# A change to a kernel

A Trainium2 kernel in Tile for eight cores. Each change is traced through the code before it is run; then its result is given, and at the end why.

## The inputs

From the reference program:

~~~python
kernel_name = 'mk_sandwich_d1_jaxref_r8_baf5f8'
~~~

The reference program's inputs, by name, type and shape, before any split over the cores:

~~~text
L0_attn_x: bfloat16 [4, 1024, 128]
L0_attn_w_qkv: bfloat16 [384, 128]
L0_attn_w_out: bfloat16 [128, 128]
L0_attn_sorf_signs: bfloat16 [16, 4, 3, 64]
L0_attn_sorf_scales: bfloat16 [16, 4, 64]
L0_ffn_gate_w: bfloat16 [8, 128]
L0_ffn_gate_b: bfloat16 [8]
L0_ffn_w1: bfloat16 [8, 128, 512]
L0_ffn_b1: bfloat16 [8, 512]
L0_ffn_w2: bfloat16 [8, 512, 128]
L0_ffn_b2: bfloat16 [8, 128]
~~~

## The kernel

This version passes the check below.

~~~python
import numpy as np
import ml_dtypes
import concourse.bass as bass
import concourse.tile as tile
from concourse import mybir
from concourse.libnrt import (
    PhysicalAddress,
    get_dma_mask_from_physical,
    logical_to_physical_core_id,
)
F32 = mybir.dt.float32
BF16 = mybir.dt.bfloat16
ACT = mybir.ActivationFunctionType
OP = mybir.AluOpType
AX = mybir.AxisListType
POOL = mybir.EngineType.Pool
NT = 512
NJ = 4
NH = 16
HD = 8
NM = 32
NE = 8
def input_shard_spec():
    return {"L0_attn_x": (("core_a", "core_b"), "hbm", None)}
def _hadamard(n):
    h = np.array([[1.0]])
    while h.shape[0] < n:
        h = np.block([[h, h], [h, -h]])
    return h
def _consts():
    packs = []
    for group in (_const_a(), _const_b()):
        cols, parts, off = {}, [], 0
        for name, arr in group:
            full = np.zeros((128, arr.shape[1]), np.float32)
            full[: arr.shape[0]] = arr
            cols[name] = (off, arr.shape[1], arr.shape[0])
            off += arr.shape[1]
            parts.append(full)
        packs.append((cols, np.concatenate(parts, axis=1).astype(ml_dtypes.bfloat16)))
    return packs
def _const_a():
    return [("ident", np.eye(128)), ("center", np.eye(128) - 1.0 / 128)]
def _const_b():
    h64 = _hadamard(64)
    e16 = np.zeros((NH, 128))
    e16[np.arange(128) // HD, np.arange(128)] = 1.0
    hmask = np.zeros((128, NH))
    hmask[np.arange(128), np.arange(128) // HD] = 1.0
    smask = np.zeros((128, 4, 9))
    for p in range(128):
        smask[p, p // NM, :] = 1.0
    return [
        ("e16", e16),
        ("h64", h64),
        ("h8rep", np.tile(h64[:, :HD], (1, NH))),
        ("hmask", hmask),
        ("hmaskS", hmask / 4096.0),
        ("smask", np.tile(smask.reshape(128, 36), (1, 4))),
    ]
def _rope():
    freqs = 10000.0 ** (-np.arange(0, HD, 2, dtype=np.float64) / HD)
    out = np.zeros((2, 128, 2, NT), np.float32)
    j, p = np.meshgrid(np.arange(NJ), np.arange(128), indexing="ij")
    sign = np.where(np.arange(128) % 2 == 0, -1.0, 1.0)[:, None]
    for half in range(2):
        pos = np.maximum(half * NT + 4 * p.ravel() + j.ravel() - 1, 0)
        d = np.arange(128) % HD
        ang = freqs[d // 2][:, None] * pos[None, :]
        out[half, :, 0] = np.cos(ang)
        out[half, :, 1] = sign * np.sin(ang)
    return out.reshape(2, 128, 2 * NT).astype(ml_dtypes.bfloat16)
def _route(arm, rank):
    base = arm.logical - arm.logical % 8
    src = arm.pa.phys
    dst = logical_to_physical_core_id(base + rank, arm.node_id_4, trn_type="TRN2")
    pa = PhysicalAddress.from_phys(dst)
    return pa.pnc, pa.rid, get_dma_mask_from_physical(src, dst)
STAGES = (
    [(e, 0, 2) for e in range(8)]
    + [(e, 2, 2) for e in range(6)]
    + [(6, 2, 1), (7, 2, 1), (6, 3, 1), (7, 3, 1)]
)
def kernel(tc, ins, outs):
    nc = tc.nc
    x_d = ins["L0_attn_x"]
    out_d = outs[0]
    (colsA, packA), (colsB, packB) = _consts()
    packA_d = nc.inline_tensor(packA, name="cpacka")
    packB_d = nc.inline_tensor(packB, name="cpackb")
    rope_d = nc.inline_tensor(_rope(), name="ropetab")
    zrow_d = nc.inline_tensor(np.zeros((1, NE * 512), ml_dtypes.bfloat16), name="zrow")
    with (
        tc.sbuf_pool(name="w", bufs=1) as wp,
        tc.sbuf_pool(name="s", bufs=1) as sp,
        tc.sbuf_pool(name="h", bufs=8) as hp,
        tc.psum_pool(name="ps", bufs=8) as pp,
        tc.manual_schedule(
            engines={POOL, mybir.EngineType.PE, mybir.EngineType.Activation, mybir.EngineType.DVE}
        ),
    ):
        def sb(shape, dt, name):
            return sp.tile(shape, dt, name=name)
        def ps(shape, dt=F32, name="b"):
            return pp.tile(shape, dt, name=name, tag="b")
        srx = wp.tile([128, 2, 144], BF16, name="srx")
        gbuf = wp.tile([128, 8, 256], BF16, name="gbuf")
        grow = [wp.tile([64, 8, 256], BF16, name=f"grow{j}") for j in range(2)]
        with tc.collective(
            replica_groups=[list(range(8))], shared_outs=[srx[:], gbuf[:], grow[0][:], grow[1][:]], sems=4
        ) as cc:
            wkv = wp.tile([128, 2, 128], BF16, name="wkv")
            nc.scalar.dma_start(
                out=wkv[:], in_=ins["L0_attn_w_qkv"][128:384, :].rearrange("(t o) e -> o t e", t=2)
            )
            cstA = wp.tile([128, packA.shape[1]], BF16, name="cstA")
            nc.sync.dma_start(out=cstA[:], in_=packA_d[:, :])
            x_sb = wp.tile([128, NJ, 128], BF16, name="x_sb")
            nc.sync.dma_start(
                out=x_sb[:],
                in_=x_d.rearrange("c l e -> (c l) e").rearrange("(p j) e -> p j e", j=NJ),
            )
            sg = wp.tile([NH, 192], BF16, name="sg")
            nc.scalar.dma_start(
                out=sg[:],
                in_=ins["L0_attn_sorf_signs"][:, 0, :, :].rearrange("h k p -> h (k p)"),
            )
            cstB = wp.tile([128, packB.shape[1]], BF16, name="cstB")
            nc.scalar.dma_start(out=cstB[:], in_=packB_d[:, :])
            gx = wp.tile([128, NM], BF16, name="gx")
            nc.gpsimd.dma_start(
                out=gx[:],
                in_=ins["L0_attn_sorf_scales"][:, 0:1, 0:NM].broadcast_to([NH, HD, NM]),
            )
            s1b = wp.tile([128, 1], BF16, name="s1b")
            nc.gpsimd.dma_start(
                out=s1b[:], in_=ins["L0_attn_sorf_signs"][:, 0, 0:1, 0:HD].rearrange("h o d -> h d o")
            )
            half = nc.sync.partition_id() % 2
            rope = wp.tile([128, 2, NT], BF16, name="rope")
            nc.sync.dma_start(
                out=rope[:].rearrange("p a t -> p (a t)"),
                in_=rope_d[bass.ds(half, 1), :, :].rearrange("o p t -> (o p) t"),
            )
            wq = wp.tile([128, 128], BF16, name="wq")
            nc.sync.dma_start(out=wq[:], in_=ins["L0_attn_w_qkv"][0:128, :])
            wo = wp.tile([128, 128], BF16, name="wo")
            nc.sync.dma_start(out=wo[:], in_=ins["L0_attn_w_out"][:, :])
            gw = wp.tile([NE, 128], BF16, name="gw")
            nc.sync.dma_start(out=gw[:], in_=ins["L0_ffn_gate_w"][:, :])
            gbc = wp.tile([NE, 1], BF16, name="gbc")
            nc.sync.dma_start(out=gbc[:], in_=ins["L0_ffn_gate_b"].rearrange("(e o) -> e o", o=1))
            b2r = wp.tile([128, 256], BF16, name="b2r")
            nc.gpsimd.memset(b2r[:], 0.0)
            for i in range(2):
                nc.sync.dma_start(
                    out=b2r[NE * i : NE * i + NE, 128 * i : 128 * i + 128], in_=ins["L0_ffn_b2"][:, :]
                )
            wl = wp.tile([128, NE, 512], BF16, name="wl")
            w1 = [wp.tile([128, 2, 512], BF16, name=f"w1_{i}") for i in range(4)]
            w2 = [wp.tile([128, 2, 4, 128], BF16, name=f"w2_{i}") for i in range(4)]
            for i in range(4):
                e2 = slice(2 * i, 2 * i + 2)
                nc.sync.dma_start(
                    out=w1[i][0:127], in_=ins["L0_ffn_w1"][e2, 0:127, :].rearrange("e d h -> d e h")
                )
                nc.sync.dma_start(out=w1[i][127:128], in_=ins["L0_ffn_b1"][e2, :].unsqueeze(0))
                if i == 0:
                    nc.sync.dma_start(
                        out=wl[127:128], in_=zrow_d[:, :].rearrange("o (e h) -> o e h", e=NE)
                    )
                if i % 2 == 0:
                    e4 = slice(2 * i, 2 * i + 4)
                    nc.sync.dma_start(
                        out=wl[0:127, e4, :],
                        in_=ins["L0_ffn_w1"][e4, 127:128, :].rearrange("e o h -> o e h").broadcast_to([127, 4, 512]),
                    )
            def fold(e, engine):
                w = w1[e // 2][:, e % 2, :]
                engine.tensor_tensor(w, w, wl[:, e, :], op=OP.subtract)
            def C(name):
                tile_, cols = (cstA, colsA) if name in colsA else (cstB, colsB)
                o, n, r = cols[name]
                return tile_[0:r, o : o + n]
            ident = C("ident")
            zero = sb([128, NT], BF16, "zero")
            nc.vector.memset(zero[:], 0.0)
            def spin(n):
                pz = ps([128, NT])
                for _ in range(n):
                    nc.tensor.matmul(pz[:], lhsT=zero[:, 0:128], rhs=zero[:], start=True, stop=True)
            spin(6)
            eps = sb([128, 1], F32, "eps")
            nc.gpsimd.memset(eps[:], 1e-5)
            nc.scalar.preload_act_table_set("natural_log_exp_and_others")
            mhalf = sb([128, NJ], F32, "mhalf")
            nc.gpsimd.memset(mhalf[:], -0.5)
            identf = sb([128, 128], F32, "identf")
            nc.gpsimd.tensor_copy(identf[:], ident)
            def inv_sqrt(out, var, **bias):
                nc.scalar.activation(out, var, ACT.Ln, **bias)
                nc.scalar.activation(out, out, ACT.Exp, scale=-0.5)
            def rstd(var, n, name):
                ve = sb([128, n], F32, name + "_ve")
                nc.vector.tensor_scalar(ve[:], var, 1e-5, None, op0=OP.add)
                r = sb([128, n], F32, name)
                nc.gpsimd.tensor_tensor(r[:], ve[:], mhalf[:, 0:n], op=OP.pow)
                return r
            pt = ps([128, 2, 128], BF16)
            for t in range(2):
                nc.tensor.transpose(pt[:, t, :], wkv[:, t, :], ident)
            wT = sb([128, 2, 128], BF16, "wT")
            nc.scalar.copy(wT[:], pt[:])
            px = ps([128, NJ, 128], BF16)
            for j in range(NJ):
                nc.tensor.transpose(px[:, j, :], x_sb[:, j, :], ident)
            def swapped(out, w):
                wp_ = w.rearrange("p (i two) -> p i two", two=2)
                op_ = out.rearrange("p (i two) -> p i two", two=2)
                for two in range(2):
                    nc.tensor.matmul(
                        op_[:, :, two], lhsT=C("center"), rhs=wp_[:, :, 1 - two], start=True, stop=True
                    )
            psg = ps([64, 2, 128])
            for t in range(2):
                nc.tensor.matmul(
                    psg[:, t, :], lhsT=sg[:, 64 * (t + 1) : 64 * (t + 2)], rhs=C("e16"), start=True, stop=True
                )
            pc = ps([128, 256])
            nc.tensor.matmul(
                pc[:], lhsT=C("center"), rhs=wT[:].rearrange("p t o -> p (t o)"), start=True, stop=True
            )
            psw = ps([128, 128])
            swapped(psw[:], wT[:, 0, :])
            st = sb([128, NJ, 6], F32, "st")
            mv = sb([128, NJ, 2], F32, "mv")
            for j in range(NJ):
                nc.vector.bn_stats(st[:, j, :], x_sb[:, j, :])
            xT = sb([128, NJ, 128], BF16, "xT")
            nc.scalar.copy(xT[:], px[:])
            for j in range(NJ):
                nc.vector.bn_aggr(mv[:, j, :], st[:, j, :])
            wch = sb([128, 256], BF16, "wch")
            nc.scalar.copy(wch[:], pc[:])
            wsw = sb([128, 128], BF16, "wsw")
            nc.scalar.copy(wsw[:], psw[:])
            xTf = xT[:].rearrange("p j t -> p (j t)")
            r1 = sb([128, NJ], F32, "r1")
            inv_sqrt(r1[:], mv[:, :, 1], bias=eps[:])
            a1 = sb([64, 128], BF16, "a1")
            nc.vector.tensor_tensor(a1[:], psg[:, 0, :], C("h8rep"), op=OP.mult)
            s3x = sb([64, 128], F32, "s3x")
            nc.vector.tensor_copy(s3x[:], psg[:, 1, :])
            vxe = sb([128, NJ], F32, "vxe")
            gs = sb([128, NM], BF16, "gs")
            nc.gpsimd.tensor_tensor(gs[:], gx[:], s1b[:].broadcast_to([128, NM]), op=OP.mult)
            gm = sb([128, NH, NM], BF16, "gm")
            nc.gpsimd.tensor_tensor(
                gm[:],
                C("hmaskS").unsqueeze(2).broadcast_to([128, NH, NM]),
                gs[:].unsqueeze(1).broadcast_to([128, NH, NM]),
                op=OP.mult,
            )
            dg = sb([128, NJ, 128], BF16, "dg")
            nc.gpsimd.tensor_tensor(
                dg[:],
                ident.unsqueeze(1).broadcast_to([128, NJ, 128]),
                r1[:].unsqueeze(2).broadcast_to([128, NJ, 128]),
                op=OP.mult,
            )
            def rotate(out, src, h):
                c = slice(256 * h, 256 * h + 256)
                nc.vector.tensor_tensor(out[:], src[:], rope[:, :, c], op=OP.mult)
            pb = ps([64, 128])
            nc.tensor.matmul(pb[:], lhsT=C("h64"), rhs=a1[:], start=True, stop=True)
            wcl = sb([128, 256], BF16, "wcl")
            nc.vector.tensor_tensor(wcl[:], pc[:], wch[:], op=OP.subtract)
            a2 = sb([64, 128], BF16, "a2")
            nc.vector.tensor_tensor(a2[:], pb[:], s3x[:], op=OP.mult)
            pk_ = [ps([128, 2, 256]) for _ in range(2)]
            kt = [sb([128, 2, 256], BF16, f"kt{h}") for h in range(2)]
            for h in range(2):
                c = slice(256 * h, 256 * h + 256)
                nc.tensor.matmul(pk_[h][:, 0, :], lhsT=wch[:, 0:128], rhs=xTf[:, c], start=True, stop=True)
                nc.tensor.matmul(pk_[h][:, 1, :], lhsT=wsw[:], rhs=xTf[:, c], start=True, stop=True)
            ptq = ps([128, 128], BF16)
            nc.tensor.transpose(ptq[:], wq[:], ident)
            wqT = sb([128, 128], BF16, "wqT")
            nc.scalar.copy(wqT[:], ptq[:])
            pcm = ps([128, NH, NM])
            nc.tensor.matmul(
                pcm[:], lhsT=a2[:], rhs=C("h64")[:, 0:NM].unsqueeze(1).broadcast_to([64, NH, NM]), start=True, stop=True
            )
            rotate(kt[0], pk_[0], 0)
            wbd = sb([128, NH, NM], BF16, "wbd")
            nc.vector.tensor_tensor(wbd[:], pcm[:], gm[:], op=OP.mult)
            wbdf = wbd[:].rearrange("p h m -> p (h m)")
            pkv = [ps([128, 2, 256]) for _ in range(2)]
            ksq = sb([128, NJ, 128], F32, "ksq")
            for jj in range(2):
                for n, ww in enumerate((wch, wcl)):
                    for i in range(2):
                        nc.tensor.matmul(
                            pkv[jj][:, i, :], lhsT=xT[:, 2 * jj + i, :], rhs=ww[:],
                            start=(n == 0 and i == 0), stop=(n == 1 and i == 1),
                        )
                for i in range(2):
                    j = 2 * jj + i
                    nc.scalar.activation(
                        ksq[:, j, :], pkv[jj][:, i, 0:128], ACT.Square, scale=r1[:, j : j + 1]
                    )
            pqw = ps([128, 2, 128])
            wqh = sb([128, 2, 128], BF16, "wqh")
            nc.gpsimd.tensor_scalar(vxe[:], mv[:, :, 1], 1e-5, None, op0=OP.add)
            xc = sb([128, NJ, 128], F32, "xc")
            nc.gpsimd.tensor_tensor(
                xc[:], x_sb[:], mv[:, :, 0:1].broadcast_to([128, NJ, 128]), op=OP.subtract
            )
            kphi = sb([128, NJ, NT], BF16, "kphi")
            nraw = sb([128, NJ, NH], F32, "nraw")
            enk = sb([128, NJ, NH], F32, "enk")
            wv = sb([128, NJ, NH], F32, "wv")
            vext = sb([128, NJ, NH, 9], F32, "vext")
            vhi = sb([128, NJ, 144], BF16, "vhi")
            vlo = sb([128, NJ, 144], BF16, "vlo")
            vf = vext[:].rearrange("p j h c -> p j (h c)")
            def norm_sum(jj):
                sl = slice(2 * jj, 2 * jj + 2)
                nc.vector.tensor_reduce(
                    nraw[:, sl, :],
                    ksq[:, sl, :].rearrange("p j (h d) -> p j h d", d=HD),
                    axis=AX.X,
                    op=OP.add,
                )
            def norm_exp(jj):
                sl = slice(2 * jj, 2 * jj + 2)
                nc.scalar.activation(enk[:, sl, :], nraw[:, sl, :], ACT.Exp, scale=-0.5)
                nc.gpsimd.tensor_copy(vext[:, sl, :, 8], enk[:, sl, :])
            def value_weight(jj):
                sl = slice(2 * jj, 2 * jj + 2)
                nc.vector.tensor_tensor(
                    wv[:, sl, :], enk[:, sl, :], r1[:, sl].unsqueeze(2).broadcast_to([128, 2, NH]), op=OP.mult
                )
            def value_half(jj):
                sl = slice(2 * jj, 2 * jj + 2)
                nc.vector.tensor_tensor(
                    vext[:, sl, :, 0:8],
                    pkv[jj][:, :, 128:256].rearrange("p j (h d) -> p j h d", d=HD),
                    wv[:, sl, :].unsqueeze(3).broadcast_to([128, 2, NH, HD]),
                    op=OP.mult,
                )
            def value_split(jj, engine):
                sl = slice(2 * jj, 2 * jj + 2)
                engine.tensor_copy(vhi[:, sl, :], vf[:, sl, :])
                engine.tensor_tensor(vlo[:, sl, :], vf[:, sl, :], vhi[:, sl, :], op=OP.subtract)
            def kfeat(j):
                pk = ps([128, NT])
                c = slice(128 * (j % 2), 128 * (j % 2) + 128)
                for n in range(2):
                    nc.tensor.matmul(
                        pk[:], lhsT=kt[j // 2][:, n, c], rhs=wbdf, start=(n == 0), stop=(n == 1)
                    )
                nc.scalar.activation(kphi[:, j, :], pk[:], ACT.Exp, scale=r1[:, j : j + 1])
            kfeat(0)
            rotate(kt[1], pk_[1], 1)
            norm_sum(0)
            norm_sum(1)
            norm_exp(0)
            norm_exp(1)
            kfeat(1)
            nc.tensor.matmul(pqw[:, 0, :], lhsT=C("center"), rhs=wqT[:], start=True, stop=True)
            swapped(pqw[:, 1, :], wqT[:])
            nc.vector.tensor_copy(wqh[:], pqw[:])
            pxn = ps([128, NJ, 128])
            for j in range(NJ):
                nc.tensor.matmul(pxn[:, j, :], lhsT=x_sb[:, j, :], rhs=dg[:, j, :], start=True, stop=True)
            value_weight(0)
            value_weight(1)
            value_half(0)
            value_split(0, nc.gpsimd)
            value_half(1)
            value_split(1, nc.vector)
            xnT = sb([128, NT], BF16, "xnT")
            def xn_copy(h):
                nc.scalar.copy(
                    xnT[:, 256 * h : 256 * h + 256], pxn[:, 2 * h : 2 * h + 2, :].rearrange("p j t -> p (j t)")
                )
            xn_copy(0)
            kfeat(2)
            kfeat(3)
            xn_copy(1)
            pwo = ps([128, 128])
            nc.tensor.matmul(pwo[:], lhsT=wo[:], rhs=C("center"), start=True, stop=True)
            woT = sb([128, 128], F32, "woT")
            pq, qt, qsq = [], [], []
            def q_rows(h):
                pq.append(ps([128, 2, 256]))
                qt.append(sb([128, 2, 256], BF16, f"qt{h}"))
                qsq.append(sb([128, 256], BF16, f"qsq{h}"))
                for n in range(2):
                    nc.tensor.matmul(
                        pq[h][:, n, :], lhsT=wqh[:, n, :], rhs=xnT[:, 256 * h : 256 * h + 256], start=True, stop=True
                    )
            q_rows(0)
            pS = ps([128, 4, 36])
            order = [(0, 0), (1, 0), (2, 0), (0, 1), (1, 1), (2, 1), (3, 0), (3, 1)]
            for j, n in order:
                for hb in range(4):
                    nc.tensor.matmul(
                        pS[:, hb, :],
                        lhsT=kphi[:, j, hb * 128 : (hb + 1) * 128],
                        rhs=(vhi, vlo)[n][:, j, hb * 36 : (hb + 1) * 36],
                        start=((j, n) == order[0] and hb == 0),
                        stop=((j, n) == order[-1] and hb == 3),
                    )
            rotate(qt[0], pq[0], 0)
            nc.scalar.activation(qsq[0][:], pq[0][:, 0, :], ACT.Square)
            sme = sb([128, 2, 144], BF16, "sme")
            sloc = sb([128, 144], F32, "sloc")
            pSf = pS[:].rearrange("p a b -> p (a b)")
            nc.vector.tensor_tensor(sme[:, 0, :], pSf, C("smask"), op=OP.mult)
            nc.vector.tensor_tensor(sloc[:], pSf, C("smask"), op=OP.mult)
            nc.vector.tensor_tensor(sme[:, 1, :], sloc[:], sme[:, 0, :], op=OP.subtract)
            fold(0, nc.gpsimd)
            for arm in tc.SwitchCoreId([POOL], n=128):
                pid_, rid_, mask_ = _route(arm, (arm.logical % 8) ^ 1)
                cc.remote_dma(
                    srx[:], sme[:], remote_sem=cc.sems[0], pid=pid_, routing_id=rid_, dma_engine_mask=mask_
                )
                cc.wait_inc(cc.sems[0], bin(mask_).count("1"), acquire=[srx[:]])
            H = range(2)
            qphi = sb([128, 4, NT], BF16, "qphi")
            po = [None, None]
            def qfeat(h, g):
                c = slice(256 * h, 256 * h + 256)
                pk = ps([128, 2, 256])
                for q in range(2):
                    hb = 2 * g + q
                    for n in range(2):
                        nc.tensor.matmul(
                            pk[:, q, :], lhsT=wbdf[:, hb * 128 : (hb + 1) * 128], rhs=qt[h][:, n, :],
                            start=(q == 0 and n == 0), stop=(q == 1 and n == 1),
                        )
                nc.scalar.activation(qphi[:, 2 * g : 2 * g + 2, c], pk[:], ACT.Exp)
            def omat(h, src, blocks=range(4)):
                for hb in blocks:
                    for i in range(2):
                        j = 2 * h + i
                        for n in range(2):
                            po_started.setdefault(h, 0)
                            po_started[h] += 1
                            nc.tensor.matmul(
                                po[h][:, i, hb * 4 : hb * 4 + 4, :],
                                lhsT=qphi[:, hb, j * 128 : (j + 1) * 128],
                                rhs=src[:, n, hb * 36 : (hb + 1) * 36],
                                start=po_started[h] == 1,
                                stop=po_started[h] == 32,
                            )
            po_started = {}
            gwf = sb([NE, 128], F32, "gwf")
            nc.gpsimd.tensor_tensor(
                gwf[:], gw[:], gw[:, 127:128].broadcast_to([NE, 128]), op=OP.subtract
            )
            nc.gpsimd.tensor_copy(gwf[:, 127:128], gbc[:])
            gws = sb([NE, 2, 128], BF16, "gws")
            nc.gpsimd.tensor_copy(gws[:, 0, :], gwf[:])
            nc.gpsimd.tensor_tensor(gws[:, 1, :], gwf[:], gws[:, 0, :], op=OP.subtract)
            eq = sb([128, NJ, NH], F32, "eq")
            def qnorm_mm(h):
                pn[h] = ps([128, 2, NH])
                for i in range(2):
                    nc.tensor.matmul(
                        pn[h][:, i, :], lhsT=qsq[h][:, i * 128 : (i + 1) * 128], rhs=C("hmask"), start=True, stop=True
                    )
            def qnorm(h):
                nc.vector.tensor_scalar(
                    eq[:, 2 * h : 2 * h + 2, :], pn[h][:], 174.0, 2.0 * float(np.log(32e-6)), op0=OP.min, op1=OP.add
                )
                nc.scalar.activation(eq[:, 2 * h : 2 * h + 2, :], eq[:, 2 * h : 2 * h + 2, :], ACT.Exp, scale=0.5)
            def w2_load(ii):
                for i in ii:
                    nc.scalar.dma_start(
                        out=w2[i][:],
                        in_=ins["L0_ffn_w2"][2 * i : 2 * i + 2].rearrange("e (p b) o -> p e b o", b=4),
                    )
            pn = [None, None]
            qfeat(0, 0)
            qfeat(0, 1)
            qnorm_mm(0)
            qnorm(0)
            q_rows(1)
            rotate(qt[1], pq[1], 1)
            nc.scalar.activation(qsq[1][:], pq[1][:, 0, :], ACT.Square)
            po[0] = ps([128, 2, NH, 9])
            omat(0, sme, (0, 1))
            omat(0, sme, (2, 3))
            omat(0, srx)
            qfeat(1, 0)
            nc.scalar.copy(woT[:], pwo[:])
            qfeat(1, 1)
            qnorm_mm(1)
            spin(1)
            fold(4, nc.vector)
            nhi = sb([128, NT], BF16, "nhi")
            x1 = [sb([128, 2, 128], F32, f"x1_{h}") for h in H]
            x1c = [sb([128, 2, 128], F32, f"x1c_{h}") for h in H]
            x1p = sb([128, 2, 128], F32, "x1p")
            gate = [sb([128, 2, NE], F32, f"gate{h}") for h in H]
            acc = [sb([128, 2, 128], F32, f"acc{h}") for h in H]
            nlo = [sb([128, 256], BF16, f"nlo{h}") for h in H]
            n1 = [[sb([128, 128], F32, f"n1_{h}{i}") for i in range(2)] for h in H]
            for h in H:
                for i in range(2):
                    nc.gpsimd.memset(n1[h][i][:, 127:128], 1.0)
            for e in range(1, 4):
                fold(e, nc.gpsimd)
            osb = [sb([128, 2, 128], F32, f"osb{h}") for h in H]
            rec = [sb([128, 2, NH], F32, f"rec{h}") for h in H]
            oT = [sb([128, 2, 128], F32, f"oT{h}") for h in H]
            lg = [sb([128, 2, NE], F32, f"lg{h}") for h in H]
            ex = [sb([128, 2, NE], F32, f"ex{h}") for h in H]
            zs = [sb([128, 2], F32, f"zs{h}") for h in H]
            pnt, pat, pot, plg = {}, {}, {}, {}
            m2, ra, m3, r3 = {}, {}, {}, {}
            def stats(src, name):
                s_ = sb([128, 2, 6], F32, name + "_s")
                m_ = sb([128, 2, 2], F32, name + "_m")
                for i in range(2):
                    nc.vector.bn_stats(s_[:, i, :], src[:, i, :])
                for i in range(2):
                    nc.vector.bn_aggr(m_[:, i, :], s_[:, i, :])
                return m_
            def heads_a(h):
                nc.vector.tensor_tensor(
                    rec[h][:], po[h][:, :, :, 8], eq[:, 2 * h : 2 * h + 2, :], op=OP.max
                )
            def heads_b(h):
                nc.vector.reciprocal(rec[h][:], rec[h][:])
            def heads_o(h):
                nc.vector.tensor_tensor(
                    osb[h][:].rearrange("p j (h d) -> p j h d", d=HD),
                    po[h][:, :, :, 0:8],
                    rec[h][:].unsqueeze(3).broadcast_to([128, 2, NH, HD]),
                    op=OP.mult,
                )
            def heads_t(h):
                pot[h] = ps([128, 2, 128])
                for i in range(2):
                    nc.tensor.transpose(pot[h][:, i, :], osb[h][:, i, :], identf[:])
            def heads_c(h):
                nc.scalar.copy(oT[h][:], pot[h][:])
            pa1 = []
            def project_out(h):
                if h == 0:
                    pat[h] = [ps([128, 128])[:] for _ in range(2)]
                else:
                    pa = ps([128, 2, 128])
                    pa1.append(pa)
                    pat[h] = [pa[:, i, :] for i in range(2)]
                for i in range(2):
                    nc.tensor.matmul(pat[h][i], lhsT=oT[h][:, i, :], rhs=woT[:], start=True, stop=True)
            def attn_copy(h):
                at = sb([128, 2, 128], F32, f"at{h}")
                nc.vector.tensor_copy(at[:], pa1[0][:])
                pat[h] = [at[:, i, :] for i in range(2)]
            va = {}
            cov = [sb([128, 2], F32, f"cov{h}") for h in H]
            ln1s = [sb([128, 2, 6], F32, f"ln1s{h}") for h in H]
            ccj = sb([128, 2, 128], F32, "ccj")
            def ln1_bn(h, i):
                nc.vector.bn_stats(ln1s[h][:, i, :], pat[h][i])
            lnv = {}
            def ln1_sq():
                va[0] = sb([128, 2], F32, "va0")[:]
                sqj = sb([128, 2, 128], F32, "sqj")
                ra[0] = sb([128, 2], F32, "ra0")
                for i in range(2):
                    nc.scalar.activation(
                        sqj[:, i, :], pat[0][i], ACT.Square, scale=float(128.0**-0.5), accum_out=va[0][:, i : i + 1]
                    )
                inv_sqrt(ra[0][:], va[0], bias=eps[:])
            def ln1(h):
                m2[h] = sb([128, 2, 2], F32, f"m2_{h}")
                for i in range(2):
                    nc.vector.bn_aggr(m2[h][:, i, :], ln1s[h][:, i, :])
                lnv[h] = sb([128, 2], F32, f"ve{h}")
                ra[h] = sb([128, 2], F32, f"ra{h}")
                va[h] = m2[h][:, :, 1]
                nc.vector.tensor_scalar(lnv[h][:], m2[h][:, :, 1], 1e-5, None, op0=OP.add)
                nc.gpsimd.tensor_tensor(ra[h][:], lnv[h][:], mhalf[:, 0:2], op=OP.pow)
            def ln1_cov(h, cols=range(2)):
                for i in cols:
                    nc.vector.tensor_tensor_reduce(
                        out=ccj[:, i, :], in0=pat[h][i], in1=xc[:, 2 * h + i, :], scale=1.0 / 64, scalar=0.0,
                        op0=OP.mult, op1=OP.add, accum_out=cov[h][:, i : i + 1],
                    )
            def ln2_w(h):
                w = sb([128, 2], F32, f"w{h}")
                for v, add in ((va[h], cov[h][:]), (w[:], vxe[:, 2 * h : 2 * h + 2])):
                    for i in range(2):
                        nc.vector.scalar_tensor_tensor(
                            w[:, i : i + 1], v[:, i : i + 1], ra[h][:, i : i + 1], add[:, i : i + 1],
                            op0=OP.mult, op1=OP.add,
                        )
                r3[h] = sb([128, 2], F32, f"r3{h}")
                if h == 0:
                    inv_sqrt(r3[h][:], w[:])
                else:
                    nc.gpsimd.tensor_tensor(r3[h][:], w[:], mhalf[:, 0:2], op=OP.pow)
            def ln2_x(h, i):
                nc.vector.scalar_tensor_tensor(
                    x1[h][:, i, :], pat[h][i], ra[h][:, i : i + 1], xc[:, 2 * h + i, :],
                    op0=OP.mult, op1=OP.add,
                )
            def normed(h):
                for i in range(2):
                    out, row, r = n1[h][i][:, 0:127], x1[h][:, i, 0:127], r3[h][:, i : i + 1]
                    if h == 0 and i == 0:
                        nc.scalar.activation(out, row, ACT.Copy, scale=r)
                    else:
                        nc.vector.tensor_scalar(out, row, r, None, op0=OP.mult)
            def rows64(cols):
                return cols.rearrange("p (b i q) -> p i b q", b=2, i=2)
            def normed_t(h):
                pnt[h] = []
                for k in range(2):
                    if h == 0 or k == 0:
                        pt_ = ps([128, 256])
                    pv = pt_[:, 128 * k : 128 * k + 128]
                    nc.tensor.transpose(pv, n1[h][k][:], identf[:])
                    pnt[h].append(pv)
                    if h == 0:
                        (nc.scalar.copy, nc.vector.tensor_copy)[k](nhi[:, 128 * k : 128 * k + 128], pv)
                if h == 1:
                    pnt[1] = [pt_[:].rearrange("p (i b q) -> p i b q", i=2, b=2)]
                    nc.scalar.copy(rows64(nhi[:, 256:512]), pnt[1][0])
            def residual(h):
                nc.gpsimd.tensor_tensor(
                    x1c[h][:], x1[h][:], mv[:, 2 * h : 2 * h + 2, 0:1].broadcast_to([128, 2, 128]), op=OP.add
                )
                if h == 1:
                    for i in range(2):
                        for b in range(2):
                            nc.sync.dma_start(
                                out=x1p[64 * i : 64 * i + 64, b, :], in_=x1c[1][64 * b : 64 * b + 64, i, :]
                            )
            def nlo_sub(h):
                if h == 1:
                    nc.vector.tensor_tensor(
                        rows64(nlo[1][:]), pnt[1][0], rows64(nhi[:, 256:512]), op=OP.subtract
                    )
                    return
                for k in range(2):
                    c = slice(128 * k, 128 * k + 128)
                    nc.vector.tensor_tensor(nlo[0][:, c], pnt[0][k], nhi[:, c], op=OP.subtract)
            def logits(h):
                plg[h] = ps([128, 2, 2, NE])
                for i in range(2):
                    c = slice(i * 128, (i + 1) * 128)
                    for n, src in enumerate((nhi[:, 256 * h : 256 * h + 256], nlo[h])):
                        nc.tensor.matmul(
                            plg[h][:, i], lhsT=src[:, c], rhs=gwT[:],
                            start=(i == 0 and n == 0), stop=(i == 1 and n == 1),
                        )
            def top2(h):
                nc.vector.tensor_copy(lg[h][:], plg[h][:, :, 0, :])
                nc.vector.tensor_tensor(lg[h][:], lg[h][:], plg[h][:, :, 1, :], op=OP.add)
                mx = sb([128, 2, 8], F32, f"mx{h}")
                for i in range(2):
                    nc.vector.max(mx[:, i, :], lg[h][:, i, :])
                nc.vector.tensor_tensor(
                    ex[h][:], lg[h][:], mx[:, :, 0:1].broadcast_to([128, 2, NE]), op=OP.subtract
                )
                nc.vector.tensor_tensor(
                    gate[h][:], lg[h][:], mx[:, :, 1:2].broadcast_to([128, 2, NE]), op=OP.is_ge
                )
            def gate_exp(h):
                nc.scalar.activation(ex[h][:], ex[h][:], ACT.Exp)
            def gates(h):
                nc.vector.tensor_reduce(zs[h][:], ex[h][:], axis=AX.X, op=OP.add)
                nc.vector.tensor_tensor(gate[h][:], gate[h][:], ex[h][:], op=OP.mult)
                nc.vector.reciprocal(zs[h][:], zs[h][:])
                nc.vector.tensor_tensor(
                    gate[h][:], gate[h][:], zs[h][:].unsqueeze(2).broadcast_to([128, 2, NE]), op=OP.mult
                )
                nc.vector.tensor_copy(gb16[h][:, 0 : 2 * NE].rearrange("p (i e) -> p i e", e=NE), gate[h][:])
            pgt, gT, py0 = {}, {}, {}
            gb16 = [sb([128, 128], BF16, f"gateb{h}") for h in H]
            for h in H:
                nc.gpsimd.memset(gb16[h][:], 0.0)
            def bias_a(h):
                pgt[h] = ps([128, 128], BF16)
                nc.tensor.transpose(pgt[h][:], gb16[h][:], ident)
                gT[h] = sb([128, 128], BF16, f"gT{h}")
                nc.vector.tensor_copy(gT[h][:], pgt[h][:])
            def bias_mm(h):
                py0[h] = ps([128, 2, 128])
                nc.tensor.matmul(
                    py0[h][:].rearrange("p i o -> p (i o)"), lhsT=gT[h][:], rhs=b2r[:], start=True, stop=True
                )
            def bias_add(h, dst):
                nc.vector.tensor_tensor(dst[:], dst[:], py0[h][:], op=OP.add)
            def l1_mm(e, j0, nj):
                w1v = w1[e // 2][:, e % 2, :].rearrange("d (p b) -> d b p", b=4)
                n = nj * 128
                per = NT // n
                phs = []
                for g in range(4 // per):
                    ph = ps([128, per, n])
                    for q in range(per):
                        nc.tensor.matmul(
                            ph[:, q, :], lhsT=w1v[:, g * per + q, :], rhs=nhi[:, j0 * 128 : j0 * 128 + n],
                            start=True, stop=True,
                        )
                    phs.append(ph)
                return phs
            def l1_ht(e, j0, nj):
                return hp.tile([128, 4, nj * 128], BF16, name="ht", tag=f"ht{nj}", bufs=4)
            def l1_ev(e, nj, phs, ht, g, engine):
                per = NT // (nj * 128)
                dst = ht[:, g * per : (g + 1) * per, :]
                if engine is nc.scalar:
                    nc.scalar.activation(dst, phs[g][:], ACT.Relu)
                else:
                    nc.vector.tensor_scalar(dst, phs[g][:], 0.0, None, op0=OP.max)
            def layer2(e, j0, nj, ht, only=None):
                cols = range(nj) if only is None else [only]
                py = ps([128, len(cols), 128])
                for n, i in enumerate(cols):
                    for b in range(4):
                        nc.tensor.matmul(
                            py[:, n, :],
                            lhsT=ht[:, b, i * 128 : (i + 1) * 128],
                            rhs=w2[e // 2][:, e % 2, b, :],
                            start=(b == 0),
                            stop=(b == 3),
                        )
                return py
            def combine(e, j0, nj, py, shared):
                h, k = j0 // 2, j0 % 2
                if shared or e == 0:
                    dst = acc[h] if e == 0 else hp.tile([128, 2, 128], F32, name="tmp", tag="tmp", bufs=3)
                    nc.vector.tensor_tensor(
                        dst[:], py[:], gate[h][:, :, e : e + 1].broadcast_to([128, 2, 128]), op=OP.mult
                    )
                    if h in py0 and e:
                        bias_add(h, dst)
                        del py0[h]
                    if e:
                        nc.gpsimd.tensor_tensor(acc[h][:], acc[h][:], dst[:], op=OP.add)
                    return
                for i in range(nj):
                    nc.vector.scalar_tensor_tensor(
                        acc[h][:, k + i, :], py[:, i, :], gate[h][:, k + i, e : e + 1], acc[h][:, k + i, :],
                        op0=OP.mult, op1=OP.add,
                    )
            orow = out_d.rearrange("c l e -> (c l e)")
            m4, r4 = {}, {}
            xo = sb([128, 2, 128], BF16, "xo")
            xor = [sb([128, 128], BF16, f"xor{i}") for i in range(2)]
            ln3s = [sb([128, 6], F32, f"ln3s{i}") for i in range(2)]
            ln3m = [sb([128, 2], F32, f"ln3m{i}") for i in range(2)]
            ln3r = [sb([128, 1], F32, f"ln3r{i}") for i in range(2)]
            def row_stats(i):
                nc.vector.bn_stats(ln3s[i][:], acc[1][:, i, :])
            def row_aggr(i):
                nc.vector.bn_aggr(ln3m[i][:], ln3s[i][:])
                inv_sqrt(ln3r[i][:], ln3m[i][:, 1:2], bias=eps[:])
            def row_center(i):
                nc.vector.tensor_scalar(acc[1][:, i, :], acc[1][:, i, :], ln3m[i][:, 0:1], None, op0=OP.subtract)
            def row_norm(i):
                nc.vector.scalar_tensor_tensor(
                    xor[i][:], acc[1][:, i, :], ln3r[i][:], x1p[:, i, :], op0=OP.mult, op1=OP.add
                )
            def final_stats(h):
                m4[h] = stats(acc[h], f"ln3_{h}")
                r4[h] = sb([128, 2], F32, f"r4{h}")
            def final_center(h):
                nc.gpsimd.tensor_tensor(
                    acc[h][:], acc[h][:], m4[h][:, :, 0:1].broadcast_to([128, 2, 128]), op=OP.subtract
                )
            def final_norm(h):
                engine = nc.gpsimd
                engine.tensor_tensor(
                    acc[h][:], acc[h][:], r4[h][:].unsqueeze(2).broadcast_to([128, 2, 128]), op=OP.mult
                )
                engine.tensor_tensor(xo[:], acc[h][:], x1c[h][:], op=OP.add)
            def final_send(parts):
                for arm in tc.SwitchCoreId([POOL, mybir.EngineType.SP], n=128):
                    me = arm.logical % 8
                    pid_, rid_, mask_ = _route(arm, 0)
                    for sem, moves, dst, out in parts:
                        for to, row in moves:
                            cc.remote_dma(
                                to(me), row, remote_sem=cc.sems[sem], pid=pid_, routing_id=rid_, dma_engine_mask=mask_
                            )
                    if me == 0:
                        tot = 0
                        base = arm.logical - me
                        d0 = arm.pa.phys
                        for r in range(8):
                            s = logical_to_physical_core_id(base + r, arm.node_id_4, trn_type="TRN2")
                            tot += bin(get_dma_mask_from_physical(s, d0)).count("1")
                        for sem, moves, dst, out in parts:
                            cc.wait_inc(cc.sems[sem], tot * len(moves), acquire=[dst[:]])
                            nc.sync.dma_start(out=out, in_=dst[:])
            def half_part():
                return (
                    1,
                    [(lambda me: gbuf[:, me, :], xo[:].rearrange("p j e -> p (j e)"))],
                    gbuf,
                    orow.rearrange("(r p h f) -> h p r f", r=8, h=2, f=256)[0],
                )
            def row_part(i):
                return (
                    2 + i,
                    [
                        (lambda me, u=u: grow[i][:, me, 128 * u : 128 * u + 128], xor[i][64 * u : 64 * u + 64, :])
                        for u in range(2)
                    ],
                    grow[i],
                    orow.rearrange("(r b q h f) -> h b q r f", r=8, b=2, h=2, f=256)[1, i],
                )
            N = len(STAGES)
            hts, phs = [None] * N, [None] * N
            def first(s):
                if phs[s] is None:
                    phs[s] = l1_mm(*STAGES[s])
                    hts[s] = l1_ht(*STAGES[s])
            def evac(s, engines):
                for g, engine in enumerate(engines):
                    if s == 12 and g == 1:
                        nc.scalar.activation(r4[0][:], r4[0][:], ACT.Exp, scale=-0.5)
                    l1_ev(STAGES[s][0], STAGES[s][2], phs[s], hts[s], g, engine)
            A, V = nc.scalar, nc.vector
            heads_a(0)
            heads_b(0)
            heads_o(0)
            heads_t(0)
            heads_c(0)
            pgw = ps([128, 2, NE], BF16)
            for n in range(2):
                nc.tensor.transpose(pgw[:, n, :], gws[:, n, :], ident[0:NE, 0:NE])
            gwT = sb([128, 2, NE], BF16, "gwT")
            qnorm(1)
            nc.scalar.copy(gwT[:], pgw[:])
            w2_load((0, 1, 2, 3))
            for e in range(5, NE):
                fold(e, nc.vector)
            po[1] = ps([128, 2, NH, 9])
            omat(1, sme, (0, 1))
            omat(1, srx, (0, 1))
            omat(1, sme, (2, 3))
            omat(1, srx, (2, 3))
            project_out(0)
            heads_a(1)
            heads_b(1)
            spin(4)
            ln1_sq()
            ln1_cov(0, [0])
            heads_o(1)
            ln1_cov(0, [1])
            heads_t(1)
            heads_c(1)
            ln2_w(0)
            spin(2)
            project_out(1)
            ln2_x(0, 0)
            ln2_x(0, 1)
            normed(0)
            normed_t(0)
            first(0)
            evac(0, (A, A))
            nlo_sub(0)
            attn_copy(1)
            first(1)
            evac(1, (A, A))
            logits(0)
            first(2)
            ln1_bn(1, 0)
            ln1_bn(1, 1)
            ln1(1)
            top2(0)
            gate_exp(0)
            evac(2, (A, A))
            ln1_cov(1)
            gates(0)
            ahead = 2
            SPLIT = N - 5
            for s in range(N):
                if s != SPLIT:
                    py = layer2(*STAGES[s], hts[s])
                if s == SPLIT - 1:
                    py_split = layer2(*STAGES[SPLIT], hts[SPLIT], only=0)
                new = list(range(ahead + 1, min(s + 4 if s < 11 else 2 * s - 6, N)))
                for t in new:
                    first(t)
                ahead = max([ahead] + new)
                if s == 9:
                    bias_a(1)
                if s != SPLIT:
                    combine(*STAGES[s], py, s < 8)
                if s == SPLIT - 1:
                    combine(STAGES[SPLIT][0], 2, 1, py_split, False)
                if s == SPLIT + 1:
                    combine(STAGES[SPLIT][0], 3, 1, layer2(*STAGES[SPLIT], hts[SPLIT], only=1), False)
                if s == 9:
                    nc.scalar.activation(r4[0][:], m4[0][:, :, 1], ACT.Ln, bias=eps[:])
                for t in new:
                    if t >= N - 4:
                        evac(t, (A,))
                    else:
                        evac(t, (A, V if t in (5, 7, 9) else A))
                if s == 0:
                    ln2_w(1)
                    ln2_x(1, 0)
                    ln2_x(1, 1)
                    residual(0)
                if s == 1:
                    normed(1)
                if s == 3:
                    normed_t(1)
                    residual(1)
                    bias_a(0)
                if s == 4:
                    nlo_sub(1)
                    bias_mm(0)
                if s == 5:
                    logits(1)
                    top2(1)
                if s == 6:
                    gate_exp(1)
                if s == 7:
                    gates(1)
                if s == 8:
                    final_stats(0)
                    final_center(0)
                if s == 9:
                    final_norm(0)
                if s == 10:
                    bias_mm(1)
                    bias_add(1, acc[1])
                if s == 11:
                    final_send([half_part()])
                if s == N - 2:
                    row_stats(0)
            row_aggr(0)
            row_stats(1)
            row_center(0)
            row_aggr(1)
            row_norm(0)
            row_center(1)
            row_norm(1)
            final_send([row_part(0), row_part(1)])
~~~

## The check

Each version is built for the chip and then run in the instruction-level simulator with its race detector on. The run must end, and the outputs must be finite and agree with the reference within bounds. A version can fail by a data race, a semaphore race, a deadlock, NaN or inf, wrong values, a read of memory that it has not written, or a refusal by the build. The simulator fills memory that was never written with NaN and refuses most reads of bytes that still belong to an earlier tile. Tile gives a tile its slot at its first write; tiles of one tag take their slots in the order in which the code first writes them, while other ready work may be reordered; a deadlock over slots is found when the kernel is built.

## Change 1, to the kernel above

~~~diff
--- before.py
+++ after.py
@@ -499,6 +499,10 @@
             nc.scalar.copy(woT[:], pwo[:])
             qfeat(1, 1)
             qnorm_mm(1)
+            pgw = ps([128, 2, NE], BF16)
+            for n in range(2):
+                nc.tensor.transpose(pgw[:, n, :], gws[:, n, :], ident[0:NE, 0:NE])
+            gwT = sb([128, 2, NE], BF16, "gwT")
             spin(1)
             fold(4, nc.vector)
             nhi = sb([128, NT], BF16, "nhi")
@@ -572,12 +576,15 @@
             lnv = {}
             def ln1_sq():
                 va[0] = sb([128, 2], F32, "va0")[:]
-                sqj = sb([128, 2, 128], F32, "sqj")
+                sqj = [sb([128, 128], F32, f"sqj{i}") for i in range(2)]
                 ra[0] = sb([128, 2], F32, "ra0")
-                for i in range(2):
-                    nc.scalar.activation(
-                        sqj[:, i, :], pat[0][i], ACT.Square, scale=float(128.0**-0.5), accum_out=va[0][:, i : i + 1]
-                    )
+                nc.vector.tensor_tensor_reduce(
+                    out=sqj[1][:], in0=pat[0][1], in1=pat[0][1], scale=1.0 / 128, scalar=0.0,
+                    op0=OP.mult, op1=OP.add, accum_out=va[0][:, 1:2],
+                )
+                nc.scalar.activation(
+                    sqj[0][:], pat[0][0], ACT.Square, scale=float(128.0**-0.5), accum_out=va[0][:, 0:1]
+                )
                 inv_sqrt(ra[0][:], va[0], bias=eps[:])
             def ln1(h):
                 m2[h] = sb([128, 2, 2], F32, f"m2_{h}")
@@ -838,10 +845,6 @@
             heads_o(0)
             heads_t(0)
             heads_c(0)
-            pgw = ps([128, 2, NE], BF16)
-            for n in range(2):
-                nc.tensor.transpose(pgw[:, n, :], gws[:, n, :], ident[0:NE, 0:NE])
-            gwT = sb([128, 2, NE], BF16, "gwT")
             qnorm(1)
             nc.scalar.copy(gwT[:], pgw[:])
             w2_load((0, 1, 2, 3))
@@ -857,9 +860,8 @@
             heads_b(1)
             spin(4)
             ln1_sq()
-            ln1_cov(0, [0])
+            ln1_cov(0, [1, 0])
             heads_o(1)
-            ln1_cov(0, [1])
             heads_t(1)
             heads_c(1)
             ln2_w(0)
~~~

### Trace

1. The hunks, in the diff's order.
 - Hunk 1 adds the `pgw` allocation (PSUM tag "b"), its two PE transposes of `gws` and the `gwT` allocation after `qnorm_mm(1)`, ahead of `spin(1)`.
 - Hunk 2 splits `sqj` into two [128, 128] F32 tiles. `pat[0][1]` goes to a DVE `tensor_tensor_reduce` with `accum_out=va[0][:, 1:2]`; `pat[0][0]` stays on ACT as Square.
 - Hunk 3 deletes the old `pgw` block after `heads_c(0)`.
 - Hunk 4 makes `ln1_cov(0, [1, 0])` one call ahead of `heads_o(1)` and drops the call behind it.

2. Hunk 1, the operands. Is `gws` written before the moved transposes? `nc.gpsimd.tensor_copy(gws[:, 0, :], gwf[:])` and the subtract into `gws[:, 1, :]` stand before `qfeat(0, 0)`, on Pool behind the `wait_inc` on `cc.sems[0]`. PE has already passed `omat(0, srx)`, which needs that same wait, so the move adds no dependency on something later. Shapes are unchanged: [8, 128] in, [128, 8] BF16 out, identity `ident[0:NE, 0:NE]`. The only reader, `nc.scalar.copy(gwT[:], pgw[:])`, comes later, after `qnorm(1)`. The names `pgw` and `gwT` are defined before that line and before `logits`.

3. Hunk 1, the slots. Tag "b" has eight bufs and each tile takes one bank. The first writes just before are: `qfeat(0,0)` pk, `qfeat(0,1)` pk, `pn[0]`, `pq[1]`, `po[0]`, `qfeat(1,0)` pk, `qfeat(1,1)` pk, `pn[1]`. Even under strict rotation, the slots go like this:
 - `pgw` takes the first pk, freed by its Exp into `qphi`.
 - `spin(1)` pz takes the second pk, freed likewise.
 - `pot[0]` takes `pn[0]`, freed by `qnorm(0)` on DVE.
 - `po[1]` takes `pq[1]`, freed by `rotate(qt[1], ...)` and the ACT Square.
 - `pat[0]` takes `po[0]`, freed by `heads_o(0)`, and the `qfeat(1,0)` pk.
 - `spin(4)` takes the `qfeat(1,1)` pk.
 - `pot[1]` takes `pn[1]`, freed by `qnorm(1)`.
 - `spin(2)` takes `pgw`, freed by the `gwT` copy.
 
 Each release is on ACT or DVE ahead of whatever waits on the new tile. After the deleted block the total number of allocations is the same as before, so later stages keep their rotation. No slot cycle appears.

4. Hunk 1, same bank. Do the two transposes and their neighbours disturb an open accumulation? `pgw` has its own bank, and `po[1]` does not start until `omat(1, sme, (0, 1))`. In a bank of its own, the moved pair has no open accumulation to spoil.

5. Hunk 2, the ACT half. `sqj[0][:]` is [128, 128], `pat[0][0]` is [128, 128], and the accumulator goes to column 0 of `va[0]`. The scale 128^-0.5 squared gives 1/128, so column 0 remains the mean of squares.

6. Hunk 2, concurrency. ACT reads `pat[0][0]` while DVE reads `pat[0][1]`. `project_out(0)` builds `[ps([128, 128])[:] for _ in range(2)]`, hence two tiles and two banks, and there is no collision. `va[0]` columns 0 and 1 are disjoint 4-byte writes. `inv_sqrt(ra[0][:], va[0], ...)` reads both, so ACT waits for DVE; DVE at that point needs only the PE matmuls of `project_out(0)` and the preceding `heads_b(1)`. No circle.

7. Hunk 2, the DVE operands. Are they legal? The new instruction has `in0=pat[0][1], in1=pat[0][1]`. In `project_out`, for h == 0, `pat[h]` entries come from `ps(...)`, which is `pp.tile`, the PSUM pool. `attn_copy`, which would make SBUF copies, is called only with h = 1. So both tensor inputs lie in PSUM. The Trainium skill's page "PSUM — Partial Sum Buffer" states that a VectorE instruction may take at most one tensor input from PSUM, and that a second one is read as zeros on trn2 without an error. Its exceptions are pointer scalars and the two MATCH_VALUE_LOAD pairs. Neither covers this instruction; that both names denote the same bytes is not listed as an exception.

8. Do the other DVE lines ever do this? `ln1_cov` uses `in0=pat[h][i]` with `in1=xc[...]`, which is SBUF. `a2` multiplies `pb` by `s3x`, copied out of PSUM first. `top2` copies `plg[h][:, :, 0, :]` to `lg` before adding the other part. `wcl` uses `pc` with SBUF `wch`. The new line is the only one with two PSUM tensors.

9. What follows if the instruction is let through with chip behaviour? The products are x * 0, so `va[0][:, 1:2]` is 0 on all partitions. Then `ra[0]` column 1 is (0 + 1e-5)^-0.5, about 316, instead of the inverse deviation of the attention row. `ln2_w(0)` forms w = (0·ra + cov)·ra + vxe with that value, and `ln2_x(0, 1)` scales the projection by 316. A quarter of the tokens (column j = 1) would be wrong, and w may even be negative, giving NaN in `inv_sqrt(r3[h][:], w[:])`. If the build enforces the operand rule, it stops before any of that.

10. Were both inputs read truly, would the scaling match? scale 1/128 with mult and add gives the same mean of squares, so arithmetic is no second fault. The output `sqj[1]` is SBUF F32 and the accumulator is SBUF F32.

11. Hunk 4. `ln1_cov(0, [1, 0])` writes `cov[0]` columns 1 and 0 and both `ccj` halves, all before `ln2_w(0)`. The following `heads_o(1)` reads `po[1]` and `rec[1]`, already produced. `heads_t(1)` waits for it on PE, and nothing DVE executes earlier depends on PE work behind `heads_t(1)`. Order holds.

12. SBUF growth: two [128, 128] F32 tiles replace one [128, 2, 128] F32 tile, 1024 bytes per partition either way. Nothing to add up.

13. Weighing. The moves of `pgw` and `cov` hold up; the one fault is the `tensor_tensor_reduce` with two PSUM tensor inputs. It is a static property of the instruction, visible as it is built, so the forecast is a refusal for an operand the hardware rules do not allow. Whether the builder checks this is not in the printed lines; if it does not, wrong values from the zeroed second input come next, with a pass only if neither builder nor simulator models the rule.

Verdict before the run: the build refuses it (chance of passing: 17 in 100).

### Result

The version was refused by the build.

~~~text
AssertionError: custom_op TENSOR_TENSOR_REDUCE: in0 and in1 are both PSUM; copy one to SBUF first
~~~

## Trying a fix

Step 7 found it: the message's `in0 and in1 are both PSUM` are the two `pat[0][1]` of the `TENSOR_TENSOR_REDUCE` in `ln1_sq`. A repair that keeps this instruction must supply one SBUF operand; a DVE copy there keeps the ACT/DVE split. No other printed line repeats the slip.

~~~diff
--- before.py
+++ after.py
@@ -579,6 +579,8 @@
                 sqj = [sb([128, 128], F32, f"sqj{i}") for i in range(2)]
                 ra[0] = sb([128, 2], F32, "ra0")
+                sqc = sb([128, 128], F32, "sqc")
+                nc.vector.tensor_copy(sqc[:], pat[0][1])
                 nc.vector.tensor_tensor_reduce(
-                    out=sqj[1][:], in0=pat[0][1], in1=pat[0][1], scale=1.0 / 128, scalar=0.0,
+                    out=sqj[1][:], in0=pat[0][1], in1=sqc[:], scale=1.0 / 128, scalar=0.0,
                     op0=OP.mult, op1=OP.add, accum_out=va[0][:, 1:2],
                 )
~~~

`in1` now lies in SBUF, as in `ln1_cov`, and the F32 copy is exact, so column 1 of `va[0]` remains the mean of squares. `sqc` adds 512 bytes per partition and no PSUM tile. The copy waits only for `project_out(0)`, so no circle forms. The remaining risk is a fault in the moved `pgw` or `ln1_cov` lines that the refusal hid; steps 3 and 11 make that small. Chance of passing: 90 in 100.

The patched version passed the check.

The run confirms that one SBUF operand satisfies the build and that the whole change then passes; it was not run on a chip. The patch cures the fault and keeps the ACT/DVE split, at the price of one DVE copy. "The copy waits only for `project_out(0)`" is false: it also stands behind `heads_b(1)` on DVE. No hunk was tested alone.

## Why change 1 failed

The rule comes from the Trainium skill's page "PSUM — Partial Sum Buffer": a VectorE instruction may take at most one tensor input from PSUM. Naming one tile twice still makes two tensor inputs.

Before the change these lines were safe because each `nc.scalar.activation(..., ACT.Square, ...)` on ScalarE had a single tensor input.

On a chip. The build refuses this version, so no program exists and nothing reaches a chip.

The trace in hindsight. The forecast was right. Step 7 decided it, by following `pat[0][1]` to `ps` and finding no SBUF copy for h = 0; step 8 rightly found no second instruction of the kind.

Step 2 is false where it puts the `gws` writes "on Pool behind the `wait_inc`": `cc.wait_inc` executes nothing here and holds no engine, and it is accesses to `srx`, not to `gws`, that wait for the count. Its conclusion on the move stands, because `gws` is still written earlier and read later.

Step 13 left open whether the builder checks the rule; the message settles that it does. The wrong values of step 9 were not run. The patched version keeps the moved `pgw` block, the split of `ln1_sq` and the reordered `ln1_cov`, so its pass supports steps 2 to 6, 10 and 11 for these hunks together, apart from the clause corrected above.

To carry over. For a VectorE instruction with more than one tensor input, new or moved from ScalarE, trace each tensor input to its pool: at most one may lie in PSUM, and pointer scalars and the inputs of the two MATCH_VALUE_LOAD pairs do not count. The same PSUM tile given as both inputs counts as two PSUM inputs.
